# A change to a kernel

A Trainium2 kernel in Tile for eight cores. Each change is traced through the code before it is run; then its result is given, and at the end why.

## The inputs

From the reference program:

~~~python
kernel_name = 'mk_adaln_d1_jaxref_r4_cea15e'
~~~

The reference program's inputs, by name, type and shape, before any split over the cores:

~~~text
L0_attn_x: bfloat16 [4, 1024, 256]
L0_attn_wq: bfloat16 [256, 256]
L0_attn_wk: bfloat16 [256, 256]
L0_attn_wv: bfloat16 [256, 256]
L0_attn_wo: bfloat16 [256, 256]
L0_ffn_router_w: bfloat16 [256, 8]
L0_ffn_router_b: bfloat16 [8]
L0_ffn_w1: bfloat16 [8, 256, 1024]
L0_ffn_b1: bfloat16 [8, 1024]
L0_ffn_w2: bfloat16 [8, 1024, 256]
L0_ffn_b2: bfloat16 [8, 256]
L0_c: bfloat16 [4, 256]
L0_wmod: bfloat16 [256, 1536]
~~~

## The kernel

This version passes the check below. Parts that the changes do not touch are left out, as marked.

~~~python
import contextlib
from concourse import bass, mybir
from concourse.libnrt import PhysicalAddress
from concourse.replica_groups import logical_to_physical_core_id
from concourse.kernels.custom_comms.operand import get_peer_info
BF = mybir.dt.bfloat16
F32 = mybir.dt.float32
ALU = mybir.AluOpType
ACT = mybir.ActivationFunctionType
AX = mybir.AxisListType
PSUM = bass.MemoryType.PSUM
ENGS = [mybir.EngineType.PE, mybir.EngineType.Activation, mybir.EngineType.DVE, mybir.EngineType.Pool,
        mybir.EngineType.SP]
POOL = [mybir.EngineType.Pool]
GROUP = [list(range(8))]
BIG = 128.0
NT = 8
NO = 4
NH = 8
E = 8
KSEL = 512
ROUNDS = 5
CAP = 112
NRES = 4
def input_shard_spec():
    return {
        "L0_attn_x": (("core_a", "core_b"), None, None),
        "L0_c": (("core_a", "core_b"), None),
        "L0_attn_wq": ("hbm", None),
        "L0_attn_wk": ("hbm", None),
        "L0_attn_wv": ("hbm", None),
    }
def _peer(arm, r):
    phys = logical_to_physical_core_id(arm.logical - arm.logical % 8 + r, arm.node_id_4)
    return PhysicalAddress.from_phys(phys, node_id=arm.node_id_4)
def _ndma(info):
    return bin(info.peer_dma_mask).count("1")
def kernel(tc, ins, outs):
# ... lines 39 to 43 left out
    with contextlib.ExitStack() as st:
        cst = st.enter_context(tc.tile_pool(name="cst", bufs=1))
        wk_ = st.enter_context(tc.tile_pool(name="wk", bufs=2))
        ast = st.enter_context(contextlib.ExitStack())
        atp = ast.enter_context(tc.tile_pool(name="atp", bufs=1))
        wa_ = ast.enter_context(tc.tile_pool(name="wa", bufs=3))
        ep = ast.enter_context(tc.tile_pool(name="ep", bufs=4))
        psA = ast.enter_context(tc.tile_pool(name="psA", bufs=2, space=PSUM))
        def pst():
            return psA.tile([128, 512], F32, name="pt_", tag="t")
        def pstb():
            return psA.tile([128, 1024], BF, name="ptb_", tag="t")
        def psS():
            return psA.tile([128, 2, 512], F32, name="pS", tag="S")
        x_sb = atp.tile([128, NT, 256], BF, name="x_sb", tag="Tx_sb")
        xv = x[0].rearrange("(t p) d -> p t d", p=128)
        wmod = atp.tile([128, 2, 1536], BF, name="wmod")
        cT = atp.tile([128, 2], BF, name="cT")
        wqkv = atp.tile([128, 3, 256], BF, name="wqkv")
        wo = atp.tile([128, 2, 256], BF, name="wo")
        rw = cst.tile([128, 2, 8], BF, name="rw")
        rb = cst.tile([128, 8], BF, name="rb")
        b1n = atp.tile([64, 128], BF, name="b1n")
        b2n = cst.tile([8, 256], BF, name="b2n")
        x_own = atp.tile([128, NO, 256], BF, name="x_own")
# ... lines 69 to 87 left out
        w1 = [cst.tile([128, 2, 1024], BF, name=f"w1{e}") for e in range(NRES)]
        w2 = [cst.tile([128, 8, 256], BF, name=f"w2{e}") for e in range(NRES)]
# ... lines 90 to 92 left out
        def asel(ap, pattern, op, fill, base, cm):
            g.affine_select(out=ap, in_=ap, pattern=pattern, compare_op=op, fill=fill, base=base, channel_multiplier=cm)
        ident = cst.tile([128, 128], BF, name="ident")
        g.memset(ident[:], 0.0)
        asel(ident[:], [[-1, 128]], ALU.not_equal, 1.0, 0, 1)
        eps = cst.tile([128, NT], F32, name="eps")
        v.memset(eps[:], -0.5)
        parc = cst.tile([128, 1], F32, name="parc")
        v.tensor_copy(parc[:], eps[:, bass.ds(par_v, 1)])
        nbig = cst.tile([128, 1], F32, name="nbig")
        v.memset(nbig[:], -BIG)
        zrow = atp.tile([1, 272], BF, name="zrow")
        v.memset(zrow[:], 0.0)
        ones = cst.tile([128, 512], BF, name="ones")
        v.memset(ones[:], 1.0)
        tri = atp.tile([128, 128], BF, name="tri")
        hm = atp.tile([128, NH], BF, name="hm")
        hm2 = atp.tile([128, 4], BF, name="hm2")
        kg = atp.tile([128, 2, 128], BF, name="kg")
        rk = atp.tile([128, 2, 128], BF, name="rk")
        a0g = atp.tile([128, 2, 128], BF, name="a0g")
        hmb = atp.tile([128, NH, 128], BF, name="hmb")
        selM = atp.tile([128, 4, 128], BF, name="selM")
        krow = atp.tile([128, 1], F32, name="krow")
        stri = cst.tile([128, 128], BF, name="stri")
        penF = atp.tile([128, 128], BF, name="penF")
        penD = atp.tile([128, 128], BF, name="penD")
        penN = atp.tile([128, 128], BF, name="penN")
        iota1 = cst.tile([128, 128], BF, name="iota1")
        zidx = atp.tile([128, 128], F32, name="zidx")
        iota16 = cst.tile([128, 16], F32, name="iota16")
        vx = atp.tile([128, NT, NH, 17], BF, name="vx")
        sels = {n: atp.tile([128, 4, 128], BF, name=f"sel{n}") for n in "VKQN"}
# ... lines 126 to 128 left out
        def constants():
# ... lines 130 to 137 left out
            v.tensor_copy(selM[:].rearrange("p b (s c) -> p b s c", s=2)[:, :, :, 32],
                          hm[:].rearrange("p (b s) -> p b s", b=4))
            v.memset(krow[:], 0.0)
            for r in (32, 96):
                v.memset(krow[r:r + 1, :], -1.0)
            g.tensor_tensor(hm2[:], hm[:, 0:4], hm[:, 4:8], op=ALU.add)
            g.memset(a0g[64:128], 1.0)
# ... lines 145 to 157 left out
        big = cst.tile([128, NO, 8, 256], BF, name="big")
        KT = atp.tile([128, 4, 1024], BF, name="KT", tag="TKT")
        QT = atp.tile([128, 4, 1024], BF, name="QT")
# ... lines 161 to 163 left out
        stt = atp.tile([128, NT, 6], F32, name="stt")
        mv = atp.tile([128, NT, 2], F32, name="mv")
        rstd = atp.tile([128, NT], F32, name="rstd")
        xT = atp.tile([128, 2, 1024], BF, name="xT", tag="TxT")
        def turn(hf):
            pt = psA.tile([128, 2, 1024], BF, name="pT", tag="S")
            for k in range(2):
                for t in range(4):
                    pe.transpose(pt[:, k, t * 128:(t + 1) * 128], x_sb[:, hf * 4 + t, k * 128:(k + 1) * 128], ident[:])
                if k and hf == 0:
                    v.tensor_copy(xT[:, k, 0:512], pt[:, k, 0:512])
                else:
                    a.activation(xT[:, k, hf * 512:(hf + 1) * 512], pt[:, k, 0:512], ACT.Copy)
        def stats(hf):
            tl = range(hf * 4, hf * 4 + 4)
            sl = slice(hf * 4, hf * 4 + 4)
            for t in tl:
                v.bn_stats(stt[:, t, :], x_sb[:, t, :])
                v.bn_aggr(mv[:, t, :], stt[:, t, :])
            v.tensor_scalar(rstd[:, sl], mv[:, sl, 1], 1e-5, None, op0=ALU.add)
            g.tensor_tensor(rstd[:, sl], rstd[:, sl], eps[:, sl], op=ALU.pow)
        modT = atp.tile([128, 10], F32, name="modT")
        sc1 = atp.tile([128, 2], F32, name="sc1")
        scb = atp.tile([128, 2], BF, name="scb")
# ... lines 188 to 191 left out
        def mod_cols(lo, hi):
            p = pst()
            for m in range(lo, hi):
                for k in range(2):
                    pe.matmul(p[:, m:m + 1], wmod[:, k, m * 128:(m + 1) * 128], scb[:, k:k + 1],
                              start=(k == 0), stop=(k == 1))
            v.tensor_copy(modT[:, lo:hi], p[:, lo:hi])
# ... lines 199 to 201 left out
        wT = atp.tile([128, 2, 384], BF, name="wT")
        wf = atp.tile([128, 2, 384], F32, name="wf", tag="Twf")
        wh = atp.tile([128, 2, 2, 384], BF, name="wh", tag="Twh")
        c2b = atp.tile([128, 384], F32, name="c2b")
        mh = atp.tile([128, 4], BF, name="mh")
        ml = atp.tile([128, 4], BF, name="ml")
        for i in range(3):
# ... lines 209 to 211 left out
            a.activation(wT[:, :, i * 128:(i + 1) * 128], pw[:, 0:256].rearrange("p (k n) -> p k n", k=2),
                         ACT.Copy, scale=0.25 if i == 0 else 1.0)
        def mod_rows(w, scale):
            c = slice(2 * w, 2 * w + 2)
            v.tensor_scalar(mh[:, c], modT[:, c], scale, None, op0=ALU.mult)
            v.scalar_tensor_tensor(ml[:, c], modT[:, c], scale, mh[:, c], op0=ALU.mult, op1=ALU.subtract)
            p = pst()
            for k in range(2):
                for hl in range(2):
                    pe.matmul(p[:, 0:384], (mh, ml)[hl][:, 2 * w + k:2 * w + k + 1].broadcast_to([128, 128]), wT[:, k, :],
                              start=(k + hl == 0), stop=(k + hl == 2))
            return p
# ... lines 224 to 232 left out
        sp = atp.tile([128, NT, 256], BF, name="sp")
        sgk = atp.tile([128, NT, 128], BF, name="sgk")
        mkp = atp.tile([128, NT, 24, 16], BF, name="mkp")
        kT = atp.tile([128, 1024], BF, name="kT")
        qT = atp.tile([128, 1024], BF, name="qT")
        skT = atp.tile([128, 1024], BF, name="skT")
        sqT = atp.tile([128, 1024], BF, name="sqT")
        oq = atp.tile([128, 1024], BF, name="oq")
        pmx = atp.tile([128, 1024], BF, name="pmx")
        pmn = atp.tile([128, 1024], BF, name="pmn")
        qm = atp.tile([128, 1024], BF, name="qm", tag="Tqm")
        ZQ = atp.tile([128, 2, 1024], BF, name="ZQ")
        tot0 = atp.tile([128, 2, 1], F32, name="tot0")
        ends_ = atp.tile([128, 2, 2, 4], F32, name="ends")
        over_ = atp.tile([128, 2, 4], BF, name="over")
        flg = atp.tile([1, 65], mybir.dt.int32, name="flg")
        wz = atp.tile([128, NT, NH], F32, name="wz")
        a0m = atp.tile([128, NH, 128], BF, name="a0m", tag="Ta0m")
        kTm = atp.tile([128, NH, 128], BF, name="kTm", tag="TkTm")
        def project(t):
            pj = pst()[:, 0:384]
            for k in range(2):
                for hl in range(2):
                    pe.matmul(pj, xT[:, k, t * 128:(t + 1) * 128], wh[:, hl, k, :],
                              start=(k + hl == 0), stop=(k + hl == 2))
            mx = wa_.tile([128, 24], F32, name="mx")
            aj = wa_.tile([128, 24, 16], F32, name="aj")
            cj = wa_.tile([128, 24, 16], F32, name="cj")
            mk = mkp[:, t]
            v.scalar_tensor_tensor(cj[:].rearrange("p g d -> p (g d)"), pj, rstd[:, t:t + 1], c2b[:],
                                   op0=ALU.mult, op1=ALU.add)
            a.activation(aj[:], cj[:], ACT.Abs)
            v.tensor_reduce(mx[:], cj[:], axis=AX.X, op=ALU.max, apply_absolute_value=True)
            v.tensor_tensor(mk, aj[:], mx[:].unsqueeze(2).broadcast_to([128, 24, 16]), op=ALU.is_ge)
            (v if t == 3 else g).tensor_tensor(sp[:, t, :].rearrange("p (g d) -> p g d", d=16), cj[:, 0:16, :], mk[:, 0:16, :], op=ALU.mult)
            g.tensor_tensor(vx[:, t, :, 0:16], cj[:, 16:24, :], mk[:, 16:24, :], op=ALU.mult)
            a.activation(sgk[:, t, :], sp[:, t, 128:256], ACT.Sign)
        def features(hf):
            s_ = slice(hf * 512, hf * 512 + 512)
            pk = pstb()
            for t in range(4):
                pe.transpose(pk[:, t * 128:(t + 1) * 128], sp[:, hf * 4 + t, 128:256], ident[:])
            pq = pstb()
            for t in range(4):
                pe.transpose(pq[:, t * 128:(t + 1) * 128], sp[:, hf * 4 + t, 0:128], ident[:])
            a.activation(kT[:, s_], pk[:, 0:512], ACT.Copy)
            v.tensor_copy(qT[:, s_], pq[:, 0:512])
            a.activation(skT[:, s_], pk[:, 0:512], ACT.Sign)
            a.activation(sqT[:, s_], pq[:, 0:512], ACT.Sign)
            q1 = wa_.tile([128, 512], BF, name="q1", bufs=1)
            q2 = wa_.tile([128, 512], BF, name="q2", bufs=1)
            for (dst, q_, op, init) in ((pmx, q1, ALU.max, -1e30), (pmn, q2, ALU.min, 1e30)):
                v.tensor_tensor_scan(dst[:, s_], kT[:, s_], kT[:, s_], init if hf == 0 else dst[:, 511:512], op0=op, op1=op)
                v.tensor_tensor(q_[:], dst[:, s_], qT[:, s_], op=ALU.mult)
            v.tensor_tensor(qm[:, s_], q1[:], q2[:], op=ALU.max)
        def keys(hf, b2):
            s_ = slice(hf * 512, hf * 512 + 512)
            p2 = psS() if hf == 0 else None
            for b in (2 * b2, 2 * b2 + 1):
                p = p2[:, b % 2, :] if hf == 0 else pst()[:]
                pe.matmul(p, sels["V"][:, b, :], kT[:, s_], start=True, stop=False)
                pe.matmul(p, sels["K"][:, b, :], skT[:, s_], start=False, stop=True)
                if hf == 1:
                    if b % 2:
                        v.tensor_scalar(KT[:, b, s_], p, krow[:, 0:1], None, op0=ALU.add)
                    else:
                        a.activation(KT[:, b, s_], p, ACT.Identity, bias=krow[:, 0:1])
            if hf == 0:
                a.activation(KT[:, 2 * b2:2 * b2 + 2, s_], p2[:], ACT.Identity, bias=krow[:, 0:1])
        def queries(hf, b2):
            s_ = slice(hf * 512, hf * 512 + 512)
            p2 = psS() if hf == 0 else None
            for b in (2 * b2, 2 * b2 + 1):
                p = p2[:, b % 2, :] if hf == 0 else pst()[:]
                pe.matmul(p, sels["V"][:, b, :], qT[:, s_], start=True, stop=False)
                pe.matmul(p, sels["Q"][:, b, :], sqT[:, s_], start=False, stop=False)
                pe.matmul(p, selM[:, b, :], qm[:, s_], start=False, stop=True)
                if b % 2:
                    v.tensor_copy(QT[:, b, s_], p)
                else:
                    a.activation(QT[:, b, s_], p, ACT.Copy)
        def counts(hf):
            ends = ends_[:, hf]
            s_ = slice(hf * 512, hf * 512 + 512)
            tt = []
            v.tensor_tensor(oq[:, s_], sqT[:, s_], sqT[:, s_], op=ALU.mult)
            for w in range(2):
                cn = pst()
                for t in range(4):
                    T = hf * 4 + t
                    lhs = sgk[:, T, :] if w else mkp[:, T, 8:16, :].rearrange("p g d -> p (g d)")
                    pe.matmul(cn[:, t * 128:t * 128 + 128], lhs, tri[:], start=(t == 0), stop=(t == 3))
                    if t < 3:
                        pe.matmul(cn[:, t * 128 + 128:512], lhs, ones[:, 0:384 - t * 128], start=False, stop=False)
                t1 = wa_.tile([128, 512], BF, name=f"t{w}", bufs=1)
                fac = (oq, sqT)[w][:, s_]
                if hf == 0:
                    v.tensor_copy(tot0[:, w, :], cn[:, 511:512])
                    v.tensor_tensor(t1[:], cn[:], fac, op=ALU.mult)
                    if w == 0:
                        a0 = wa_.tile([128, 128], F32, name="a0")
                        v.scalar_tensor_tensor(a0[:], cn[:, 0:128], -2.0, zidx[:], op0=ALU.mult, op1=ALU.add)
                else:
                    v.scalar_tensor_tensor(t1[:], cn[:], tot0[:, w, :], fac, op0=ALU.add, op1=ALU.mult)
                e_ = cn[:].rearrange("p (t i) -> p t i", t=4)[:, :, 127]
                if hf == 0:
                    v.tensor_copy(ends[:, w, :], e_)
                else:
                    v.tensor_scalar(ends[:, w, :], e_, tot0[:, w, 0:1], None, op0=ALU.add)
                tt.append(t1)
                yield
            for gr in range(2):
                r_ = slice(gr * 64, gr * 64 + 64)
                v.tensor_tensor(ZQ[64:128, gr, s_], tt[0][r_], tt[1][r_], op=ALU.add)
                v.tensor_copy(ZQ[0:64, gr, s_], oq[r_, s_])
            if hf == 0:
                ok = wa_.tile([128, 128], BF, name="ok")
                v.tensor_tensor(ok[:], skT[:, 0:128], skT[:, 0:128], op=ALU.mult)
                for gr in range(2):
                    r_ = slice(gr * 64, gr * 64 + 64)
                    v.scalar_tensor_tensor(a0g[0:64, gr, :], ok[r_], 1024.0, a0[r_], op0=ALU.mult, op1=ALU.max)
                for gr in range(2):
                    g.tensor_tensor(a0m[:, 4 * gr:4 * gr + 4, :], a0g[:, gr, :].unsqueeze(1).broadcast_to([128, 4, 128]),
                                    hm2[:].unsqueeze(2).broadcast_to([128, 4, 128]), op=ALU.mult)
                for gr in range(2):
                    r_ = slice(gr * 64, gr * 64 + 64)
                    g.tensor_copy(kg[0:64, gr, :], kT[r_, 0:128])
                    g.tensor_copy(rk[0:64, gr, :], skT[r_, 0:128])
                    a.activation(rk[64:128, gr, :], kT[r_, 0:128], ACT.Abs)
                    g.tensor_tensor(kTm[:, 4 * gr:4 * gr + 4, :], kg[:, gr, :].unsqueeze(1).broadcast_to([128, 4, 128]),
                                    hm2[:].unsqueeze(2).broadcast_to([128, 4, 128]), op=ALU.mult)
        def overflows(hf):
            ends, over = ends_[:, hf], over_[:, hf]
            v.scalar_tensor_tensor(ends[:, 1, :], ends[:, 1, :], -1.0, ends[:, 1, :], op0=ALU.mult, op1=ALU.max)
            v.tensor_tensor(ends[:, 0, :], ends[:, 0, :], ends[:, 1, :], op=ALU.add)
            v.tensor_scalar(over, ends[:, 0, :], 128.5, None, op0=ALU.is_gt)
            yield
            p = pst()
            for t in range(4):
                pe.matmul(p[0:1, t * 8:t * 8 + 8], over[:, t:t + 1], hm[:], start=True, stop=True)
            v.tensor_copy(flg[0:1, hf * 32:hf * 32 + 32], p[0:1, 0:32])
            if hf == 1:
                with nc.allow_low_precision("small integer counts"):
                    v.tensor_reduce(flg[0:1, 64:65], flg[0:1, 0:64], axis=AX.X, op=ALU.add)
        def zero_weights(hf):
            p = pst()
            for t in range(4):
                T = hf * 4 + t
                pe.matmul(p[:, t * 8:t * 8 + 8], qm[:, T * 128:(T + 1) * 128], hm[:], start=True, stop=True)
            a.activation(wz[:, hf * 4:hf * 4 + 4, :].rearrange("p t h -> p (t h)"), p[:, 0:32], ACT.Exp, scale=-1.0)
        unitsA = [[(0, 0, 512)], [(1, 128, 384), (3, 384, 128)], [(2, 256, 256)]]
        unitsB = [[(0, 512, 512)], [(1, 512, 512)], [(2, 512, 512)], [(3, 512, 512)], [(4, 512, 512)],
                  [(5, 640, 384), (7, 896, 128)], [(6, 768, 256)]]
        pvs = {}
        def pv_fence(hf, T2, first):
            if first:
                pvs[hf, T2] = psA.tile([128, 2, NH, 17], F32, name="pv", tag="v")
            pe.matmul(pvs[hf, T2][:].rearrange("p t h d -> p (t h d)"), zrow[:, 0:128], zrow[:, 0:272], start=first, stop=not first)
        def pv_add(hf, T, h, lhs, rhs):
            pe.matmul(pvs[hf, T % 4 // 2][:, T % 2, h, :], lhs, rhs, start=False, stop=False)
        def scores(unit, b):
            n = sum(u[2] for u in unit)
            pS = psS()
            c = 0
            for (kb, q0, w) in unit:
                for s in range(2):
                    pe.matmul(pS[:, s, c:c + w], KT[64 * s:64 * s + 64, b, kb * 128:(kb + 1) * 128],
                              QT[64 * s:64 * s + 64, b, q0:q0 + w], start=True, stop=(q0 != kb * 128))
                if q0 == kb * 128:
                    for s in range(2):
                        pe.matmul(pS[:, s, c:c + 128], ident[:], penF[:], start=False, stop=True)
                c += w
            et = ep.tile([128, 2, 512], BF, name="et")
            a.activation(et[:, :, 0:n], pS[:, :, 0:n], ACT.Exp, bias=nbig[:, 0:1])
            return et
        def values(hf, unit, b, et):
            for s in range(2):
                c = 0
                for (kb, q0, w) in unit:
                    for i in range(w // 128):
                        pv_add(hf, q0 // 128 + i, 2 * b + s, et[:, s, c + i * 128:c + i * 128 + 128], vx[:, kb, 2 * b + s, :])
                    c += w
        pvc = atp.tile([128, NT, NH, 17], F32, name="pvc")
        def collect(hf):
            for T2 in range(2):
                T_ = slice(hf * 4 + T2 * 2, hf * 4 + T2 * 2 + 2)
                pv_fence(hf, T2, False)
                if hf == 0:
                    v.tensor_copy(pvc[:, T_], pvs[hf, T2][:])
                else:
                    v.tensor_tensor(pvc[:, T_], pvs[hf, T2][:], tzs[:, T_], op=ALU.add)
        def negatives():
            f1 = atp.tile([128, NH, 128], BF, name="f1", tag="Twf")
            mn = atp.tile([128, NH, 128], BF, name="mn", tag="Twh")
            qn = atp.tile([128, 4, 128], BF, name="qn")
            en = atp.tile([128, NH, 128], BF, name="en", tag="Tx_sb")
# ... lines 429 to 451 left out
            for s in range(2):
                p = pst()
                pe.matmul(p[:], ident[:], penF[:].unsqueeze(1).broadcast_to([128, 4, 128]), start=True, stop=False)
                for b in range(4):
                    pe.matmul(p[:, b * 128:b * 128 + 128], KT[64 * s:64 * s + 64, b, 0:128], qn[64 * s:64 * s + 64, b, :],
                              start=False, stop=(b == 3))
                a.activation(env[:, s], p[:].rearrange("p (b i) -> p b i", b=4), ACT.Exp, bias=nbig[:, 0:1])
                yield
            v.tensor_tensor(en[:], en[:], mn[:], op=ALU.mult)
# ... lines 461 to 466 left out
        att = atp.tile([128, 2, NO, 128], BF, name="att")
        tzs = atp.tile([128, NT, NH, 17], F32, name="tzs", tag="TxT")
        own = atp.tile([128, NO, 128], BF, name="own")
        rcv = atp.tile([128, NO, 128], BF, name="rcv")
        def zeros(T):
            c_ = slice(T * 128, T * 128 + 128)
            zs = []
            for gr in range(2):
# ... lines 475 to 478 left out
                z = wa_.tile([128, 4, 128], BF, name="zs", bufs=4)
                if T == 0:
                    v.tensor_tensor(z[:], p[:].rearrange("p (h i) -> p h i", h=4), penD[:].unsqueeze(1).broadcast_to([128, 4, 128]), op=ALU.is_lt)
                else:
                    v.tensor_scalar(z[:].rearrange("p h i -> p (h i)"), p[:], 129.0, None, op0=ALU.is_lt)
                zs.append(z)
                yield
            p = pst()
# ... lines 487 to 491 left out
        def finish(hf):
            for T2 in range(2):
                s2 = slice(hf * 4 + T2 * 2, hf * 4 + T2 * 2 + 2)
                rec = wa_.tile([128, 2, NH], F32, name="rec")
                v.reciprocal(rec[:], pvc[:, s2, :, 16])
                v.tensor_tensor(att[:, :, hf * 2 + T2, :].rearrange("p t (h d) -> p t h d", d=16), pvc[:, s2, :, 0:16],
                                rec[:].unsqueeze(3).broadcast_to([128, 2, NH, 16]), op=ALU.mult)
        def slow():
            some = nc.values_load(flg[0:1, 64:65], engines=ENGS, min_val=0, max_val=64 * 128)
            sc = atp.tile([128, 2, 1024], F32, name="sc", tag="TKT")
            so, sw = sc[:, 0, :], sc[:, 1, :]
            rel = atp.tile([128, 1024], mybir.dt.int16, name="rel", tag="Ta0m")
            pr = atp.tile([128, 1024], BF, name="pr", tag="TkTm")
            prT = atp.tile([128, 1024], BF, name="prT", tag="Tqm")
            t128 = atp.tile([128, NT], F32, name="t128")
            m8 = atp.tile([128, 8], F32, name="m8")
            nm = atp.tile([128, 1], F32, name="nm")
            qh = atp.tile([128, 128], BF, name="qh")
# ... lines 510 to 514 left out
            with tc.If(some > 0, preferred_fallthrough_block=False):
                with tc.For_i(0, NT, 1) as T:
                    with tc.For_i(0, NH, 1) as h:
                        f = nc.values_load(flg[0:1, bass.ds(T * NH + h, 1)], engines=ENGS, min_val=0, max_val=128)
                        with tc.If(f > 0):
# ... lines 520 to 525 left out
                            for r in range(8):
                                src = so if r == 0 else sw
                                v.max(out=m8[:], in_=src)
                                v.match_replace(out=sw, in_to_replace=m8[:], in_values=src, imm_value=-3e38)
                                if r == 0:
                                    v.tensor_scalar(nm[:], m8[:, 0:1], -1.0, None, op0=ALU.mult)
                            a.activation(pr[:], so, ACT.Exp, bias=nm[:, 0:1])
                            v.scalar_tensor_tensor(pr[:], sw, -2e38, pr[:], op0=ALU.is_lt, op1=ALU.mult)
                            p = pstb()
# ... lines 535 to 543 left out
        def drain(gen):
            for _ in gen:
                pass
        gbb = cst.tile([128, 256], F32, name="gbb")
        cbb = cst.tile([128, 2, 256], BF, name="cbb")
        b1T = cst.tile([128, 64], F32, name="b1T")
        woT = atp.tile([128, 2, 256], BF, name="woT")
        gsg = atp.tile([128, 4], F32, name="gsg")
        wog = atp.tile([128, 2, 256], BF, name="wog")
        t8 = atp.tile([128, 2, 2, 8], F32, name="t8")
        t8b = atp.tile([128, 2, 2, 2, 8], BF, name="t8b")
        wr = atp.tile([128, 2, 2, 8], BF, name="wr")
        wrf = atp.tile([128, 2, 8], F32, name="wrf")
        rmean = atp.tile([128, 8], F32, name="rmean")
        c2r = atp.tile([128, 8], F32, name="c2r")
# ... lines 559 to 591 left out
                for t in range(2):
                    pe.transpose(p[:, (ks * 2 + t) * 128:(ks * 2 + t + 1) * 128], wog[:, t, ks * 128:(ks + 1) * 128], ident[:])
            v.tensor_copy(woT[:].rearrange("p s n -> p (s n)"), p[:, 0:512])
            yield
        def turns(*gens):
            gens = list(gens)
            while gens:
                for gn in list(gens):
                    try:
                        next(gn)
                        yield
                    except StopIteration:
                        gens.remove(gn)
        done = []
        def of_zeros():
            for T in range(4):
                yield from zeros(T)
            while 0 not in done:
                yield
            v.tensor_tensor(pvc[:, 0:4], pvc[:, 0:4], tzs[:, 0:4], op=ALU.add)
            finish(0)
            while 1 not in done:
                yield
            for T in range(4, NT):
                yield from zeros(T)
        def of_keys(neg):
            yield from neg
            done.append(0)
            yield from overflows(0)
        def of_counts(rows):
            yield from counts(1)
            zero_weights(1)
            done.append(1)
            yield
            g.memset(big[:], 0.0)
            yield from rows
            yield from overflows(1)
        def filler():
            c0, rows, neg = counts(0), later_rows(), negatives()
            for t in range(4, 8):
                project(t)
                yield
            next(c0)
            yield
            next(c0)
            yield
            drain(c0)
            zero_weights(0)
            next(rows)
            yield
            features(1)
            yield
            next(neg)
            yield
            next(neg)
            yield
            for f, b2 in ((keys, 0), (queries, 0), (queries, 1), (keys, 1)):
                f(1, b2)
                yield
            yield from turns(of_zeros(), of_keys(neg), of_counts(rows))
        constants()
        for t in range(4):
            project(t)
        stats(1)
        turn(1)
        features(0)
        keys(0, 0)
        keys(0, 1)
        queries(0, 0)
        queries(0, 1)
        with tc.manual_schedule(engines={mybir.EngineType.PE}):
            work = [(hf, unit, b) for hf in range(2) for unit in (unitsA, unitsB)[hf] for b in range(4)]
            for T2 in range(2):
                pv_fence(0, T2, True)
            chunks = filler()
            ets = []
            for n in range(len(work) + 2):
                if n < len(work):
                    ets.append(scores(*work[n][1:]))
                if n >= 2:
                    m = n - 2
                    if m and work[m][0] != work[m - 1][0]:
                        for T2 in range(2):
                            pv_fence(1, T2, True)
                    values(*work[m], ets[m])
                    if m + 1 < len(work) and work[m + 1][0] != work[m][0]:
                        collect(0)
                next(chunks, None)
                if n > 14 and n % 2:
                    next(chunks, None)
            drain(chunks)
            collect(1)
        slow()
        finish(1)
        x1 = cst.tile([128, NO, 256], F32, name="x1")
        h2 = cst.tile([128, NO, 256], BF, name="h2")
        scs = cst.tile([128, NO, E], F32, name="scs")
        st2 = atp.tile([128, NO, 6], F32, name="st2")
        mv2 = atp.tile([128, NO, 2], F32, name="mv2")
        rs2 = atp.tile([128, NO], F32, name="rs2")
        lg = atp.tile([128, NO, E], F32, name="lg")
        red = atp.tile([128, NO], F32, name="red")
        a2i = atp.tile([128, E, NO], F32, name="a2i")
        a2o = cst.tile([128, 8, NO], F32, name="a2o")
        with tc.collective(replica_groups=GROUP, shared_outs=[rcv[:]], sems=1, stream="x") as cc:
            for arm in tc.SwitchCoreId(POOL):
                me = arm.logical % 8
                dst = _peer(arm, me ^ 1)
# ... lines 700 to 704 left out
        aT = atp.tile([128, 2, NO, 128], BF, name="aT")
        for ks, src in enumerate((own, rcv)):
# ... lines 707 to 709 left out
            if ks == 0:
                a.activation(aT[:, ks].rearrange("p n i -> p (n i)"), p[:, 0:512], ACT.Copy)
            else:
                a.activation(aT[:, ks, 0:2].rearrange("p n i -> p (n i)"), p[:, 0:256], ACT.Copy)
                v.tensor_copy(aT[:, ks, 2:4].rearrange("p n i -> p (n i)"), p[:, 256:512])
        x1bs = []
        pws = []
        for hf in range(2):
            p = psS()[:, 0, :]
            for n in range(2):
                pe.matmul(p[:, n * 256:(n + 1) * 256], aT[:, 0, hf * 2 + n, :], woT[:, 0, :], start=True, stop=False)
                pe.matmul(p[:, n * 256:(n + 1) * 256], aT[:, 1, hf * 2 + n, :], woT[:, 1, :], start=False, stop=True)
            pws.append(p)
        for hf in range(2):
            o2 = slice(hf * 2, hf * 2 + 2)
            v.tensor_tensor(x1[:, o2, :], pws[hf].rearrange("p (n c) -> p n c", n=2), x_own[:, o2, :], op=ALU.add)
            x1b = wa_.tile([128, 2, 256], BF, name="x1b", bufs=2)
            a.activation(x1b[:], x1[:, o2, :], ACT.Copy)
            x1bs.append(x1b)
        for o in range(NO):
            v.bn_stats(st2[:, o, :], x1[:, o, :])
        for o in range(NO):
            v.bn_aggr(mv2[:, o, :], st2[:, o, :])
        v.tensor_scalar(rs2[:], mv2[:, :, 1], 1e-5, None, op0=ALU.add)
        g.tensor_tensor(rs2[:], rs2[:], eps[:, 0:NO], op=ALU.pow)
        pr_ = pst()
        for hf in range(2):
            p = psA.tile([128, 2, 1024], BF, name="pT", tag="S")[:, 0, :]
            for n in range(2):
                for k in range(2):
                    pe.transpose(p[:, (k * 2 + n) * 128:(k * 2 + n + 1) * 128], x1bs[hf][:, n, k * 128:(k + 1) * 128], ident[:])
            hT = wa_.tile([128, 2, 256], BF, name="hT", bufs=2)
            a.activation(hT[:].rearrange("p k n -> p (k n)"), p[:, 0:512], ACT.Copy)
            for n in range(2):
                o = hf * 2 + n
                for k in range(2):
                    for hl in range(2):
                        pe.matmul(pr_[:, o * 8:o * 8 + 8], hT[:, k, n * 128:(n + 1) * 128], wr[:, hl, k, :], start=(k + hl == 0), stop=(k + hl == 2))
        bc = lambda t: t.unsqueeze(2).broadcast_to([128, NO, E])
        v.tensor_tensor(lg[:], pr_[:, 0:32].rearrange("p (o e) -> p o e", o=NO), bc(rs2[:]), op=ALU.mult)
        v.tensor_tensor(lg[:], lg[:], c2r[:].unsqueeze(1).broadcast_to([128, NO, E]), op=ALU.add)
        v.tensor_reduce(red[:], lg[:], axis=AX.X, op=ALU.max)
        v.tensor_tensor(lg[:], lg[:], bc(red[:]), op=ALU.subtract)
        a.activation(lg[:], lg[:], ACT.Exp)
        v.tensor_reduce(red[:], lg[:], axis=AX.X, op=ALU.add)
        v.reciprocal(red[:], red[:])
        v.tensor_tensor(a2i[:].rearrange("p e o -> p o e"), lg[:], bc(red[:]), op=ALU.mult)
        v.tensor_copy(scs[:], a2i[:].rearrange("p e o -> p o e"))
        with tc.collective(replica_groups=GROUP, shared_outs=[a2o[:]], sems=1, stream="a2a") as cc:
            inc = cc.remote_dma_broadcast_einops(a2o[:], a2i[:], remote_sem=cc.sems[0], rearrange="R p S f -> S p R f")
            cc.wait_inc(cc.sems[0], inc, acquire=[a2o[:]])
        lo_ = cst.tile([128, 1], F32, name="lo_")
        v.memset(lo_[:], 0.0)
        sv = a2o[:].rearrange("p r f -> p (r f)")
        w = 1.0
        for r in range(ROUNDS):
            w /= 16.0
            th = wk_.tile([128, 16], F32, name="th")
            cm = wk_.tile([128, 16, 32], BF, name="cm")
            ct = wk_.tile([128, 16], BF, name="ct")
            nn = wk_.tile([128, 1], F32, name="nn")
            v.tensor_scalar(th[:], iota16[:], w, lo_[:, 0:1], op0=ALU.mult, op1=ALU.add)
            v.tensor_tensor(cm[:], sv.unsqueeze(1).broadcast_to([128, 16, 32]),
                            th[:].unsqueeze(2).broadcast_to([128, 16, 32]), op=ALU.is_ge)
            with nc.allow_low_precision("counts up to 32 are exact in bf16"):
                v.tensor_reduce(ct[:], cm[:], axis=AX.X, op=ALU.add)
            p = pst()
            pe.matmul(p[:, 0:16], ones[:, 0:128], ct[:], start=True, stop=True)
            v.tensor_scalar(th[:], p[:, 0:16], KSEL - 0.5, 0.0, op0=ALU.is_ge, op1=ALU.add, accum_out=nn[:])
            v.scalar_tensor_tensor(lo_[:], nn[:], w, lo_[:], op0=ALU.mult, op1=ALU.add)
        scl = atp.tile([128, 2], BF, name="scl")
        rsl = atp.tile([128, NO], F32, name="rsl")
        v.scalar_tensor_tensor(scl[:], a2o[:, 0, 0:2], 0.0, scb[:], op0=ALU.mult, op1=ALU.add)
        v.scalar_tensor_tensor(rsl[:], a2o[:, 0, :], 0.0, rs2[:], op0=ALU.mult, op1=ALU.add)
        for part in (3, 4, 5):
            p = psS()[:, 0, :]
            for k in range(2):
                pe.matmul(p[:, 0:256], scl[:, k:k + 1].broadcast_to([128, 128]), wmod[:, k, part * 256:(part + 1) * 256], start=(k == 0), stop=(k == 1))
            if part == 3:
                v.tensor_copy(cbb[:, 0, :], p[:, 0:256])
            elif part == 4:
                v.tensor_scalar(cbb[:, 1, :], p[:, 0:256], 1.0, None, op0=ALU.add)
            else:
                gb1 = wa_.tile([128, 256], F32, name="gb1", bufs=1)
                v.tensor_scalar(gb1[:], p[:, 0:256], 0.0, 2.0, op0=ALU.is_ge, op1=ALU.mult)
                v.tensor_scalar(gbb[:], p[:, 0:256], -1.0, None, op0=ALU.mult)
                v.tensor_tensor(gbb[:], gbb[:], p[:, 0:256], op=ALU.max)
                v.tensor_scalar(gbb[:], gbb[:], 0.25, None, op0=ALU.max)
                v.scalar_tensor_tensor(gbb[:], gb1[:], -1.0, gbb[:], op0=ALU.add, op1=ALU.mult)
        for hf in range(2):
            o2 = slice(hf * 2, hf * 2 + 2)
            xh = wa_.tile([128, 2, 256], BF, name="xh", bufs=1)
            for n in range(2):
                o = hf * 2 + n
                v.tensor_scalar(xh[:, n, :], x1[:, o, :], mv2[:, o, 0:1], rsl[:, o:o + 1], op0=ALU.subtract, op1=ALU.mult)
            g.tensor_tensor(xh[:], xh[:], cbb[:, 1, :].unsqueeze(1).broadcast_to([128, 2, 256]), op=ALU.mult)
            g.tensor_tensor(h2[:, o2, :], xh[:], cbb[:, 0, :].unsqueeze(1).broadcast_to([128, 2, 256]), op=ALU.add)
        ast.close()
        late = st.enter_context(tc.tile_pool(name="late", bufs=1, reuse_waits="tile"))
        for e in range(NRES, E):
            w1.append(late.tile([128, 2, 1024], BF, name=f"w1{e}"))
            w2.append(late.tile([128, 8, 256], BF, name=f"w2{e}"))
            sy.dma_start(out=w1[e][:], in_=ins["L0_ffn_w1"][e].rearrange("(k p) f -> p k f", p=128))
            sy.dma_start(out=w2[e][:], in_=ins["L0_ffn_w2"][e].rearrange("(t p) h -> p t h", p=128))
        msel = late.tile([128, 8, NO], F32, name="msel")
        msk = late.tile([128, E, NO], F32, name="msk")
        slot = late.tile([128, NO, E], F32, name="slot")
        gmb = late.tile([128, NO, E], BF, name="gmb")
        gT = late.tile([8, NO, 128], BF, name="gT")
        with tc.tile_pool(name="ps1", bufs=4, space=PSUM, reuse_waits="tile") as ps:
            hi_ = late.tile([128, 1], F32, name="hi_")
            abv = late.tile([128, 32], BF, name="abv")
            abn = late.tile([128, 1], F32, name="abn")
            abb = late.tile([128, 1], BF, name="abb")
            eq = late.tile([128, 32], BF, name="eq")
            eqs = late.tile([128, 32], BF, name="eqs")
            cum = late.tile([128, 33], BF, name="cum")
            need = late.tile([128, 1], F32, name="need")
            v.tensor_scalar(hi_[:], lo_[:], w, None, op0=ALU.add)
            v.tensor_scalar(abv[:], sv, hi_[:, 0:1], 0.0, op0=ALU.is_ge, op1=ALU.add, accum_out=abn[:])
            v.tensor_scalar(eq[:], sv, lo_[:, 0:1], None, op0=ALU.is_ge)
            v.tensor_copy(abb[:], abn[:])
            perm = lambda t: t.rearrange("p (b s o) -> p b o s", b=4, s=2)
# ... lines 833 to 836 left out
            p = ps.tile([128, 512], F32, name="pc", tag="t")
# ... lines 838 to 846 left out
            mskb = late.tile([128, NO, E], BF, name="mskb")
            car = late.tile([128, NO, E], BF, name="car")
# ... lines 849 to 853 left out
            p = ps.tile([128, 512], F32, name="pc", tag="t")
# ... lines 855 to 858 left out
            slotb = late.tile([128, NO, E], BF, name="slotb")
            v.tensor_copy(slotb[:], slot[:])
            ovt = late.tile([128, 32], BF, name="ovt")
            ovs = late.tile([128, 1], F32, name="ovs")
            ovb = late.tile([128, 1], BF, name="ovb")
            flx = late.tile([1, 1], mybir.dt.int32, name="flx")
            v.tensor_scalar(ovt[:], slot[:].rearrange("p o e -> p (o e)"), CAP + 0.5, 0.0, op0=ALU.is_gt, op1=ALU.add, accum_out=ovs[:])
            v.tensor_copy(ovb[:], ovs[:])
            p = ps.tile([128, 512], F32, name="pc", tag="t")
            pe.matmul(p[0:1, 0:1], ovb[:], ones[:, 0:1], start=True, stop=True)
            v.tensor_copy(flx[:], p[0:1, 0:1])
            p = ps.tile([128, 1024], BF, name="pg", tag="t")
# ... lines 871 to 873 left out
        oh = late.tile([128, NO, E, CAP], BF, name="oh")
        ohT = late.tile([128, E, NO, 128], BF, name="ohT")
        hs = late.tile([128, 2, E, CAP], BF, name="hs")
        gs = late.tile([128, E], F32, name="gs")
        eo = late.tile([128, E, 256], BF, name="eo")
        res = late.tile([128, NO, 256], BF, name="res")
        with (tc.tile_pool(name="psY", bufs=1, space=PSUM, reuse_waits="tile") as psY,
              tc.tile_pool(name="psF", bufs=5, space=PSUM, reuse_waits="tile") as psF,
              tc.tile_pool(name="fp", bufs=3) as fp):
            pgs = psY.tile([128, 512], F32, name="pgs")
            for eg in range(2):
# ... lines 885 to 888 left out
                for k in range(2):
                    p = psF.tile([128, 512], F32, name="ph", tag="t")
# ... lines 891 to 894 left out
            for e in range(E):
                h1 = fp.tile([128, 8, CAP], BF, name="h1")
                for f4 in range(2):
                    p = psF.tile([128, 512], F32, name="pf", tag="t")
# ... lines 899 to 903 left out
                    for fi in range(4):
                        ft = f4 * 4 + fi
                        if fi % 2 == 0:
                            a.activation(h1[:, ft, :], p[:, fi * CAP:(fi + 1) * CAP], ACT.Relu,
                                         bias=b1T[:, e * 8 + ft:e * 8 + ft + 1])
                        else:
                            v.tensor_scalar(h1[:, ft, :], p[:, fi * CAP:(fi + 1) * CAP],
                                            b1T[:, e * 8 + ft:e * 8 + ft + 1], 0.0, op0=ALU.add, op1=ALU.max)
# ... lines 912 to 914 left out
                p = psF.tile([128, 1024], BF, name="pot", tag="t")
# ... lines 916 to 918 left out
                p = psF.tile([128, 512], F32, name="pe2", tag="t")
# ... lines 920 to 922 left out
            slx = late.tile([128, NO, E], F32, name="slx")
            y1x = late.tile([128, 256], F32, name="y1x")
# ... lines 925 to 931 left out
            with tc.If(extra > 0, preferred_fallthrough_block=False):
                with tc.For_i(1, -(-512 // CAP), 1) as _:
                    v.tensor_scalar(slx[:], slx[:], -float(CAP), None, op0=ALU.add)
                    with tc.For_i(0, E, 1) as ex:
# ... lines 936 to 939 left out
                        for k in range(2):
                            p = psF.tile([128, 512], F32, name="ph", tag="t")
# ... lines 942 to 944 left out
                        for ft in range(8):
                            p = psF.tile([128, 512], F32, name="pf", tag="t")
                            for k in range(2):
                                pe.matmul(p[:, 0:CAP], w1x[:, k, ft * 128:(ft + 1) * 128], hsx[:, k], start=(k == 0), stop=(k == 1))
                            a.activation(h1x[:, ft], p[:, 0:CAP], ACT.Relu, bias=b1T[:, bass.ds(ex * 8 + ft, 1)])
                        p = psF.tile([128, 512], F32, name="pe2", tag="t")
                        for ft in range(8):
                            pe.matmul(p[0:CAP, 0:256], h1x[:, ft], w2x[:, ft], start=(ft == 0), stop=(ft == 7))
                        a.activation(eox[0:CAP], p[0:CAP, 0:256], ACT.Copy)
                        p = psF.tile([128, 1024], BF, name="pot", tag="t")
# ... lines 955 to 957 left out
                        for o in range(NO):
                            p = psF.tile([128, 512], F32, name="pyx", tag="t")
# ... lines 960 to 962 left out
            for o in range(NO):
                py = psY.tile([128, 256], F32, name="py", bufs=2)
# ... lines 965 to 967 left out
                y1 = wk_.tile([128, 256], F32, name="y1")
# ... lines 969 to 971 left out
        for o in range(NO):
            with tc.collective(replica_groups=GROUP, shared_outs=[big[:, o]], sems=1, stream=f"out{o}") as cc:
                for arm in tc.SwitchCoreId(POOL):
                    me = arm.logical % 8
                    if me == 0:
                        cc.wait_entry_barrier(synchronizes=[big[:, o]])
                        tot_ = sum(_ndma(get_peer_info(_peer(arm, r), arm.pa)) for r in range(1, 8))
                        cc.wait_inc(cc.sems[0], tot_, acquire=[big[:, o]])
                    else:
                        dst = _peer(arm, 0)
                        info = get_peer_info(arm.pa, dst)
# ... lines 983 to 989 left out
~~~

## The check

Each version is built for the chip and then run in the instruction-level simulator with its race detector on. The run must end, and the outputs must be finite and agree with the reference within bounds. A version can fail by a data race, a semaphore race, a deadlock, NaN or inf, wrong values, a read of memory that it has not written, or a refusal by the build. The simulator fills memory that was never written with NaN and refuses most reads of bytes that still belong to an earlier tile. Tile gives a tile its slot at its first write; tiles of one tag take their slots in the order in which the code first writes them, while other ready work may be reordered; a deadlock over slots is found when the kernel is built. The race detector takes semaphore waits and drains, with what follows from them, as order. Queue order serves between TensorE's matmuls and transposes, except in the row-tile case below; on another engine it does not order a compute instruction's write after an earlier compute instruction's read, whatever the distance. It also counts as data races, when nothing orders them, two engines on one PSUM bank and 32-partition quadrant, reads included; two matmuls from different row tiles of one tiling mode into one bank and quadrant; and two Pool instructions in which different Q7 cores both read or both write the same 16 partitions, the cores being counted from each operand's start partition. A wait on an engine's compute instruction covers its earlier compute instructions. Most reads of SBUF or PSUM bytes last written under another tensor's name are refused, padding included.

## Change 1, to the kernel above

~~~diff
--- before.py
+++ after.py
@@ -293,10 +293,7 @@
                 pe.matmul(p, sels["V"][:, b, :], kT[:, s_], start=True, stop=False)
                 pe.matmul(p, sels["K"][:, b, :], skT[:, s_], start=False, stop=True)
                 if hf == 1:
-                    if b % 2:
-                        v.tensor_scalar(KT[:, b, s_], p, krow[:, 0:1], None, op0=ALU.add)
-                    else:
-                        a.activation(KT[:, b, s_], p, ACT.Identity, bias=krow[:, 0:1])
+                    a.activation(KT[:, b, s_], p, ACT.Identity, bias=krow[:, 0:1])
             if hf == 0:
                 a.activation(KT[:, 2 * b2:2 * b2 + 2, s_], p2[:], ACT.Identity, bias=krow[:, 0:1])
         def queries(hf, b2):
@@ -361,6 +358,7 @@
                     a.activation(rk[64:128, gr, :], kT[r_, 0:128], ACT.Abs)
                     g.tensor_tensor(kTm[:, 4 * gr:4 * gr + 4, :], kg[:, gr, :].unsqueeze(1).broadcast_to([128, 4, 128]),
                                     hm2[:].unsqueeze(2).broadcast_to([128, 4, 128]), op=ALU.mult)
+        flagged = []
         def overflows(hf):
             ends, over = ends_[:, hf], over_[:, hf]
             v.scalar_tensor_tensor(ends[:, 1, :], ends[:, 1, :], -1.0, ends[:, 1, :], op0=ALU.mult, op1=ALU.max)
@@ -371,7 +369,8 @@
             for t in range(4):
                 pe.matmul(p[0:1, t * 8:t * 8 + 8], over[:, t:t + 1], hm[:], start=True, stop=True)
             v.tensor_copy(flg[0:1, hf * 32:hf * 32 + 32], p[0:1, 0:32])
-            if hf == 1:
+            flagged.append(hf)
+            if len(flagged) == 2:
                 with nc.allow_low_precision("small integer counts"):
                     v.tensor_reduce(flg[0:1, 64:65], flg[0:1, 0:64], axis=AX.X, op=ALU.add)
         def zero_weights(hf):
@@ -640,10 +639,6 @@
             next(rows)
             yield
             features(1)
-            yield
-            next(neg)
-            yield
-            next(neg)
             yield
             for f, b2 in ((keys, 0), (queries, 0), (queries, 1), (keys, 1)):
                 f(1, b2)
@@ -759,7 +754,7 @@
             inc = cc.remote_dma_broadcast_einops(a2o[:], a2i[:], remote_sem=cc.sems[0], rearrange="R p S f -> S p R f")
             cc.wait_inc(cc.sems[0], inc, acquire=[a2o[:]])
         lo_ = cst.tile([128, 1], F32, name="lo_")
-        v.memset(lo_[:], 0.0)
+        v.tensor_scalar(lo_[:], rs2[:, 0:1], 0.0, None, op0=ALU.mult)
         sv = a2o[:].rearrange("p r f -> p (r f)")
         w = 1.0
         for r in range(ROUNDS):
~~~

### Trace

**Step 1. The hunks.**
- H1, `keys`: for `hf == 1` both values of `b % 2` leave PSUM through ScalarE `Identity` with bias `krow`. Buffers: `KT[:, b, 512:1024]`, tag "t" tiles of `psA`.
- H2, a Python list `flagged = []` before `overflows`.
- H3, `overflows`: the reduce into `flg[0:1, 64:65]` is emitted by whichever half is second, not by `hf == 1`.
- H4, `filler`: two `next(neg)` with their yields are gone, so all of `negatives` runs inside `turns`. Touches tags "Twf", "Twh", "Tx_sb", "t" and the trip numbers of everything after.
- H5, `lo_` is set by VectorE from `rs2[:, 0:1]` times 0.0 instead of a memset.

**Step 2. H1, legality and value.** Before, odd `b` took `v.tensor_scalar(KT[:, b, s_], p, krow[:, 0:1], None, op0=ALU.add)`. Now ScalarE computes `func(scale*in + bias)` with scale 1, which is p + krow: the same sum. The operand is a [128, 512] fp32 PSUM tile, one 2 KiB bank; the output is bf16 in SBUF, and the bias a [128, 1] fp32 pointer. The narrow-write rule concerns PSUM outputs only. `krow` is filled in `constants()`, by a memset and then rows 32 and 96, before any `keys` call. Each half's tile is read by one engine, and Tile orders that read against the two matmuls. A sound replacement.

**Step 3. H4, trip numbers.** `filler` is advanced once per n, after `scores` and `values` of that trip. Now:
- n=0..3: `project(4..7)`
- n=4, 5: two steps of `counts(0)`
- n=6: drain of c0, `zero_weights(0)`, `next(rows)`
- n=7: `features(1)`
- n=8: `keys(1,0)`; n=9: `queries(1,0)`; n=10: `queries(1,1)`; n=11: `keys(1,1)`
- n=12: `turns` begins.

Before, the four calls sat at n=10..13 and `turns` began at 14. Second steps per trip come only for odd n above 14.

**Step 4. Do second-half scores read KT or QT before they are written?** `unitsA` has 3 units × 4 values of b, so work items 0..11 are the first half and item 12 is emitted at n=12. Item 12 reads `KT[..., 0, 0:128]` and `QT[..., 0, 512:1024]`; `queries(1,0)` was at n=9. Items 13 to 15 need b = 1, 2, 3, written by n=10. KT columns from 512 are first needed for kb=4, work item 28. The move is two trips earlier, and `features(1)` at n=7 precedes it with `qT`, `sqT` and `qm`. Every read has its writer ahead in the code.

**Step 5. Can `of_zeros` add into `pvc` before `collect(0)`?** `turns` now starts at n=12. `collect(0)` is emitted when m=11, thus n=13, and before that trip's `next(chunks)`. At n=12 `of_zeros` does one step of `zeros(0)`; at n=13 `of_keys` does the first step of `neg`. The add `v.tensor_tensor(pvc[:, 0:4], pvc[:, 0:4], tzs[:, 0:4], op=ALU.add)` stands after four `zeros`, each with at least two yields, and after `while 0 not in done`. At least eight rounds of `turns` pass first, so it comes far later than n=13. `pvc[:, 0:4]` is written by then.

**Step 6. Does `neg` starting later lose an order?** `done.append(0)` follows `yield from neg`, and `of_zeros` waits for it, so `finish(0)` still comes after all of `negatives`. The `while` loops yield rather than block; `of_counts` reaches `done.append(1)` without needing `neg`, and `neg` without needing either flag. No Python-level cycle.

`neg` also used to finish after n=13, since `turns` only began at 14 and printed steps remained, so its final result could not depend on being ahead of `collect(0)`. Relative to `zeros(0)`, `neg` only becomes later. Lines 429 to 451, 461 to 466 and part of `zeros` are left out, so what the first two steps write is not guessed.

**Step 7. Slots.** f1 takes "Twf" after `wf`, mn takes "Twh" after `wh`, and en takes "Tx_sb" after `x_sb`. The last printed reads are `project(7)` at n=3 for `wh`, and `turn(1)`, `stats(1)` before the loop for `x_sb`. First writes move later, so each tag keeps its printed order. `tzs` follows `xT`, last read at n=3 too, and is first needed in `turns`.

PE order is fixed by `manual_schedule`. Printed users of tag "t" such as `counts`, `overflows` after its yield and the s loop of `negatives` allocate and evacuate within one step. Two slots therefore turn over without a tile waiting on a later matmul. Whether a hidden step of `negatives` holds a tile over a yield is not visible; formerly `keys(1,0)`, which makes two "t" tiles, followed the second step.

**Step 8. H2 and H3: does the longer `neg` break the flags?** `of_keys` runs `overflows(0)` after a `neg` that now has two more steps in `turns`, so `overflows(1)` may come first. With the old test on `hf == 1` the sum could have read an unwritten `flg[0:1, 0:32]`. Now `flagged.append(hf)` follows the copy, and `len(flagged) == 2` holds only after both copies. `flagged` is built once; each half appends once, giving exactly one reduce, still inside `allow_low_precision`. `ends_` and `over_` are split by hf. `drain(chunks)` completes both before `slow()` loads `flg[0:1, 64:65]`. The reordering is covered.

**Step 9. H5.** `rs2` is written as `[128, 4]` by the add and by Pool's pow with -0.5, before the softmax. Variance plus 1e-5 is positive, so the power is finite and times 0.0 gives 0. Input and output are fp32 SBUF [128, 1]. Tile makes VectorE wait for Pool's write. `rs2` lives in `atp`, closed only at `ast.close()`, later. `lo_` is written before the first round reads `lo_[:, 0:1]`. Value unchanged.

**Step 10. Weighing.** No printed line yields a fault. The riskiest new order is the reduce of `flg` after the flip of the two halves, closed by `if len(flagged) == 2:`; next is the `pvc` add, closed by `while 0 not in done:` and by `collect(0)` at n=13. What remains is the hidden body of `negatives` now interleaved with `zeros` and `counts(1)`, where a held tile could make a slot cycle. The forecast is a pass.

Verdict before the run: it passes the check (chance of passing: 87 in 100).

### Result

The version passed the check.

## Why change 1 passed

A near version read memory that it had not written, or went out of bounds:

~~~text
concourse.bass_interp.WorkerFailure: Worker process crashed during simulation: 1 (exit code 1), 2 (exit code 1), 3 (exit code 1), 4 (exit code 1), 5 (exit code 1), 6 (exit code 1), 7 (exit code 1), 8 (exit code 1)
Worker 1 raised RuntimeError: Attempt to read data for sbuf tensor flg_313 (id: 82) accessed memory that's partially uninitialized
(The other workers' errors are in this exception's `raised`, and on stderr.)
~~~

From that version to this one:

~~~diff
--- before.py
+++ after.py
@@ -359,4 +359,5 @@
                     g.tensor_tensor(kTm[:, 4 * gr:4 * gr + 4, :], kg[:, gr, :].unsqueeze(1).broadcast_to([128, 4, 128]),
                                     hm2[:].unsqueeze(2).broadcast_to([128, 4, 128]), op=ALU.mult)
+        flagged = []
         def overflows(hf):
             ends, over = ends_[:, hf], over_[:, hf]
@@ -369,5 +370,6 @@
                 pe.matmul(p[0:1, t * 8:t * 8 + 8], over[:, t:t + 1], hm[:], start=True, stop=True)
             v.tensor_copy(flg[0:1, hf * 32:hf * 32 + 32], p[0:1, 0:32])
-            if hf == 1:
+            flagged.append(hf)
+            if len(flagged) == 2:
                 with nc.allow_low_precision("small integer counts"):
                     v.tensor_reduce(flg[0:1, 64:65], flg[0:1, 0:64], axis=AX.X, op=ALU.add)
~~~

Dropping the two `next(neg)` steps from `filler` leaves all of `negatives` to run inside `turns`, where `of_keys` must exhaust it before `yield from overflows(0)`. Meanwhile `of_counts` goes through `counts(1)`, the rest of `rows` and on to `overflows(1)`. With `neg` longer there, `overflows(1)` can be emitted ahead of `overflows(0)`.

Under the old test `if hf == 1:` the reduce over `flg[0:1, 0:64]` would then be emitted when only columns 32 to 63 had been written. The near version differs only in that test, and its run stopped with a read of `flg_313` that was "partially uninitialized". The message names the tensor, not the instruction; the reduce is the reader, since it is the only instruction that the differing lines move, and with it moved the run passes.

In this version `flagged.append(hf)` follows each copy into `flg`, and `if len(flagged) == 2:` lets only the later half emit the reduce, so all 64 columns have writers before it in the code, whichever half comes first. In the kernel before the change, the two early `neg` steps presumably kept `overflows(0)` first. The deciding rule is the check's refusal to read bytes that were never written. `drain(chunks)` finishes both halves before `slow()` loads column 64.

The trace in hindsight. The forecast was right. Step 8 decided it: it found that the longer `neg` can flip the two `overflows` calls and closed it with `len(flagged) == 2`. Its "may come first" is borne out by the near run, which read part of `flg` unwritten.

The trip numbers recount: `turns` moves from n=14 to n=12, `collect(0)` stays at n=13, and kb=4 is first needed at work item 28.

Steps 6 and 7 stopped at the left-out body of `negatives` and part of `zeros`. The pass settles the doubt of step 10 for the build and the simulator: no slot cycle arises from a "t" tile held over a yield. It settles nothing about the chip.

To carry over. When steps are removed from a hand-interleaved set of generators, recheck which half now finishes last, and check that any reduce over both halves is tied to the later finish and not to a fixed half.
